# A change to a kernel

A Trainium2 kernel in raw Bass. Each change is traced through the code before it is run; then its result is given, and at the end why.

## The inputs

The reference program's inputs, by name, type and shape:

~~~text
x: float32 [10000, 512]
src: int32 [5000]
dst: int32 [5000]
edge_attr_64: float32 [5000, 64]
L0_gnn_W_e: float32 [64, 512]
L0_gnn_b_e: float32 [512]
L0_gnn_W1: float32 [512, 1024]
L0_gnn_b1: float32 [1024]
L0_gnn_g1: float32 [1024]
L0_gnn_beta1: float32 [1024]
L0_gnn_W2: float32 [1024, 512]
L0_gnn_b2: float32 [512]
L0_gnn_g2: float32 [512]
L0_gnn_beta2: float32 [512]
L0_gnn_eps: float32 []
L0_ffn_controller: float32 [512, 16, 4]
L0_ffn_f1: float32 [512, 16, 4, 32]
L0_ffn_f2: float32 [16, 4, 32, 512]
~~~

## The kernel

This version passes the check below. Parts that the changes do not touch are left out, as marked.

~~~python
import numpy as np
import concourse.bass as bass
from concourse import mybir
from contextlib import ExitStack
F32 = mybir.dt.float32
F32R = mybir.dt.float32r
I32 = mybir.dt.int32
ALU = mybir.AluOpType
ACT = mybir.ActivationFunctionType
AX = mybir.AxisListType
N, H = 10000, 512
E, ED = 5000, 64
P = 128
KH = H // P
F = 2 * H
KF = F // P
EPS = 1e-5
EP, ET = 125, 40
EW = 4
# ... lines 20 to 27 left out
RT = CW // SUB
GT = 16
NE, NS, FF = 16, 4, 32
ES = NE * NS
GB = P // GT
TB = 8
BW = TB * P
NB = -(-N // BW)
NT = -(-N // P)
TL = NT - (NB - 1) * TB
F2P = 4
QB = ES // GT
GH = GB // 2
HP = P // 2
UB = 3
def wait_apart(eng, met, *waits):
    found = [(sem, value if isinstance(value, int) else eng.to_reg(value)) for sem, value in waits]
    eng.wait_ge(*met)
    for sem, value in found:
        eng.wait_ge(sem, value)
def edge_aggregate(nc, sem, psum, ident, x, src, dst, edge_attr, W_e, b_e, agg, W1, w1, vectors, vec, w2):
    with ExitStack() as ctx:
        def sb(name, shape, dt=F32):
            return ctx.enter_context(nc.sbuf_tensor(name, shape, dt))
        zeros = sb("zeros", [P, ZC])
        web = sb("web", [ED + 1, H])
        before = sb("before", [P, EW * EP])
# ... lines 55 to 88 left out
        with nc.Block() as block:
# ... lines 90 to 146 left out
            def _(pool):
                nc.gpsimd.memset(scol[:, :], 0).then_inc(const, 1)
                nc.gpsimd.iota(dcol[:, :].rearrange("p (w i) -> p w i", i=EW), pattern=[[0, EN], [P, EW]], base=N,
                               channel_multiplier=1).then_inc(const, 1)
                nc.gpsimd.memset(before[:, :], 1.0).then_inc(const, 1)
                pool.wait_ge(const, 3)
                nc.gpsimd.affine_select(out=before[:, :], in_=before[:, :], compare_op=ALU.is_gt, fill=0.0,
                                        base=(EW - 1) * EP, pattern=[[-1, EW * EP]], channel_multiplier=1).then_inc(const, 1)
                nc.gpsimd.iota(trash[:, :], pattern=[[P, EW]], base=N, channel_multiplier=1,
                               allow_small_or_imprecise_dtypes=True).then_inc(const, 1)
# ... lines 157 to 267 left out
            def _(pe):
                def turn(w):
                    if w >= 1:
                        pe.wait_ge(etr, w)
                    for t in window(w):
                        j = t % EW
                        last = nc.tensor.transpose(tp[0:ED, j * EP:(j + 1) * EP], ea[:, t, :], ident[0:EP, 0:EP])
                    last.then_inc(tpr, 1)
                def spread(w):
                    if w >= 1:
                        pe.wait_ge(sl, EW * w)
                    for t in window(w):
                        j = t % EW
                        last = nc.tensor.transpose(drow[0:EP, j * EP:(j + 1) * EP], dcolf[0:EP, t:t + 1].to_broadcast([EP, EP]),
                                                   ident[0:EP, 0:EP])
                    last.then_inc(drp, 1)
# ... lines 284 to 291 left out
                def add_up(w):
                    pe.wait_ge(mlr, EW * (w + 1))
                    for t in window(w):
# ... lines 295 to 297 left out
                        for i in range(j, EW):
# ... lines 299 to 301 left out
                            last = nc.tensor.matmul(cps[t % 2][0:EP, :], pick, mlo[0:EP, s, :], start=False,
# ... lines 303 to 324 left out
def product(nc, out, w_hi, w_lo, a_hi, a_lo, chunks, m, ready=None):
    cols = slice(m * P, (m + 1) * P)
    for k in range(chunks):
# ... lines 328 to 331 left out
        last = nc.tensor.matmul(out, w_lo[:, k, cols], a_hi[:, k, :], start=False, stop=(k == chunks - 1))
    return last
def gnn_up(nc, sem, psum, ident, mhalf, x, agg, w1, vec, h1T, stats1, W2, w2):
    with ExitStack() as ctx:
        def sb(name, shape, dt=F32):
            return ctx.enter_context(nc.sbuf_tensor(name, shape, dt))
# ... lines 338 to 340 left out
        at = [sb(f"at{i}", [P, SUB, H]) for i in range(2)]
# ... lines 342 to 368 left out
        def static(c, least):
            return isinstance(c, int) and c < least
        with nc.Block() as block:
            @block.sync
            def _(sp):
                def load(c, b):
                    if not static(c, 2):
                        sp.wait_ge(hrd, (c - 1) * SUB)
                    for table, to, done in ((x, xt, ldx), (agg, at, lda)):
                        rows = table[span(c), :].rearrange("(j p) h -> p j h", p=RT)
# ... lines 379 to 404 left out
            def _(pool):
# ... lines 406 to 409 left out
                def body(c, b):
                    root(c, b)
                    if isinstance(c, int) and c <= 2:
                        half = range((c - 1) * KF // 2, c * KF // 2)
# ... lines 414 to 423 left out
            def _(dve):
# ... lines 425 to 454 left out
                def stats(c, b, m0, m1):
# ... lines 456 to 495 left out
            def _(pe):
                def turn(c, b):
                    if static(c, 1):
                        for j in range(SUB):
                            pe.wait_ge(hrd, j + 1)
                            for k in range(KH):
                                last = nc.tensor.transpose(tb[k][:, j * RT:(j + 1) * RT],
# ... lines 503 to 508 left out
                    for k in range(KH):
                        for j in range(SUB):
                            last = nc.tensor.transpose(tb[k][:, j * RT:(j + 1) * RT], ht[0:RT, j, k * P:(k + 1) * P],
# ... lines 512 to 527 left out
def norm_constants(nc, dve, pool_root, gam, bet, stats, mv, ve, rs, sc, sh, sems, n, rows):
# ... lines 529 to 536 left out
    nc.vector.tensor_tensor(rs[:, :], mv[:, :, 0], sc[:, :], ALU.mult).then_inc(tmr, 1)
    dve.wait_ge(tmr, 1)
    nc.vector.tensor_tensor(sh[:, :], bet[:, :], rs[:, :], ALU.subtract).then_inc(shr, 1)
def gnn_down(nc, sem, psum, mhalf, h1T, vec, w2, h2T, stats1, stats2):
    with ExitStack() as ctx:
        def sb(name, shape, dt=F32):
            return ctx.enter_context(nc.sbuf_tensor(name, shape, dt))
# ... lines 544 to 562 left out
        def static(c, least):
            return isinstance(c, int) and c < least
# ... lines 565 to 570 left out
        def half(c, b, of):
            return (c - b) * (of // 2) + of
        with nc.Block() as block:
# ... lines 574 to 603 left out
            def _(dve):
# ... lines 605 to 612 left out
                def stats(c, b):
# ... lines 614 to 618 left out
                stats(0, 0)
                with dve.Fori(1, NCH // 2) as it:
                    low(it * 2, 0)
                    stats(it * 2 - 1, 1)
                    low(it * 2 + 1, 1)
                    stats(it * 2, 0)
                stats(NCH - 1, 1)
                dve.wait_ge(str_, NCH * KH)
            @block.scalar
            def _(act):
                act.wait_ge(nrm[5], 1)
                def nonlinear(c, b):
                    if not static(c, 1):
                        act.wait_ge(ldh[b], half(c, b, 16) - (16 if b == 0 else 0))
                    if not static(c, 2):
                        act.wait_ge(mmr, (c - 1) * KH)
                    for k in range(KF):
                        if not static(c, 1):
                            act.wait_ge(lor, (c - 1) * KF + k + 1)
                        elif k % (KF // PIECES) == 0:
# ... lines 639 to 643 left out
                def evict(c, b):
                    if not static(c, 2):
                        act.wait_ge(sto[b], half(c, b, 16) - 16)
# ... lines 647 to 661 left out
            def _(pe):
                def multiply(c, b):
                    if not static(c, 1):
                        pe.wait_ge(lor, (c + 1) * KF)
                    for m in range(KH):
                        if not static(c, 2):
                            pe.wait_ge(evr, (c - 2) * KH + m + 1)
                        part = (lambda k: pe.wait_ge(lor, k + 1)) if static(c, 1) and m == 0 else None
                        product(nc, psum[4 * b + m][:, 0:CW], whi, wlo, ahi[b], alo[b], KF, m, part).then_inc(mmr, 1)
                chunks(pe, multiply)
def mixture(nc, sem, psum, ident, mhalf, x, h2T, x1d, vec, controller, f1, f2, out, stats2):
    with ExitStack() as ctx:
        def sb(name, shape, dt=F32):
# ... lines 675 to 684 stand in the diff
        sc, sh = sb("scale2", [P, KH]), sb("shift2", [P, KH])
        h2 = [sb(f"h2in{i}", [P, KH, 2 * P]) for i in range(2)]
        x1 = [sb(f"x1_{i}", [P, H]) for i in range(2)]
        st, mv = sb("st2", [P, 6]), sb("mvx", [P, 2])
        ve, rs = sb("vex", [P, 1]), sb("rsx", [P, 1])
# ... lines 690 to 713 stand in the diff
        ldh = [sem(f"h2_loaded{i}") for i in range(2)]
        ldx = [sem(f"x_loaded{i}") for i in range(2)]
        x1s = [sem(f"x1_stored{i}") for i in range(2)]
        ldb = [sem(f"x1_back_loaded{i}") for i in range(2)]
        ots = [sem(f"out_stored{i}") for i in range(2)]
        gr, t1, x1r = sem("g_ready"), sem("g_transposed"), sem("x1_ready")
        bst, bag, vpe, rst = sem("x1_stats"), sem("x1_meanvar"), sem("x1_var_eps"), sem("x1_rstd")
        xnr, xhr, xlr, t2, xTr = sem("xn2_ready"), sem("xn2_hi_r"), sem("xn2_lo_r"), sem("xn2_transposed"), sem("xn2T_ready")
        pnr = sem("perm_new_ready")
        lgp, lgr, mxr, pTr = sem("logits_psum"), sem("logits_ready"), sem("max_ready"), sem("permT_ready")
        ptp, pbr, yp, yr = sem("perm_transposed"), sem("perm_bd_ready"), sem("y_psum"), sem("y_ready")
# ... lines 725 to 731 stand in the diff
            if k * TB + j >= (NB - 1) * TB:
                j += (k - (NB - 1)) * TB
                return N - TL * P + j * P
            return k * BW + j * P
        def by2(t, par, of):
            return (t - par) * (of // 2) + of
        def blocks(eng, body):
            for k in range(NB + 1):
                body(k if k < NB else None, k - 1 if k > 0 else None)
        UNITS = TB * QB
        QE = NE // QB
        def exists(k, j):
# ... lines 744 to 749 stand in the diff
                yield "silu", (1, 0, KH)
                yield "turn_g", 0
# ... lines 752 to 788 stand in the diff
                        yield "sums", m
# ... lines 790 to 826 stand in the diff
            if front is not None:
                yield "inner", 0
        def relu(op, q, s, *more):
            return op(ibd[32 * s:32 * s + 32, QE * q:QE * q + QE, :, s, :],
                      bD[q % 2][32 * s:32 * s + 32, 0:QE * TB * GB].rearrange("p (e j g) -> p e j g", e=QE, g=GB), *more)
# ... lines 832 to 835 left out
        with nc.Block() as block:
            @block.sync
            def _(sp):
                def load_weights(i):
                    if i < KH:
                        sp.dma_start(f1s[:, i, :], f1[i * P:(i + 1) * P].rearrange("p e s f -> p (e s f)")).then_inc(wf1, 16)
                    elif i < KH + F2P:
                        es = slice((i - KH) * (NE // F2P), (i - KH + 1) * (NE // F2P))
                        sp.dma_start(f2s[:, es, :], f2[es].rearrange("e s f d -> (s f) e d")).then_inc(wf2, 16)
                def load_h(k, p):
                    pair = k * (TB // 2) + p
                    if not static(pair, 2):
                        sp.wait_ge(t1, (pair - 1) * 2)
                    width = min(2, tiles(k) - 2 * p) * P if p < TB // 2 else 2 * P
                    sp.dma_start(h2[p % 2][:, :, 0:width], h2T[:, :, bass.ds(row(k, 2 * p), width)].rearrange("m p n -> p m n"))\
                        .then_inc(ldh[p % 2], 16)
# ... lines 852 to 858 stand in the diff
                    sp.wait_ge(x1r, t + 1)
                    sp.dma_start(x1d[bass.ds(t * P, P), :], x1[j % 2][:, :]).then_inc(x1s[j % 2], 16)
                def load_back(kb, j):
                    t = kb * TB + j
                    sp.wait_ge(x1s[j % 2], by2(t, j % 2, 16))
                    if not static(t, 2):
                        sp.wait_ge(ots[j % 2], by2(t, j % 2, 16) - 16)
# ... lines 866 to 869 left out
                    sp.dma_start(out[bass.ds(row(kb, j), P), :], x1b[j % 2][:, :]).then_inc(ots[j % 2], 16)
                def body(k, kb):
                    if static(k, 1):
                        load_h(k, 0)
# ... lines 874 to 882 stand in the diff
                    for what, n in schedule(k, kb):
                        if what == "turn_g":
                            if n % 2 and exists(k, n + 3):
# ... lines 886 to 889 left out
                        if what == "norm" and exists(k, n + 2):
                            load_x(k, n + 2)
                        if what == "rows":
                            load_back(kb, n)
                        if what == "result":
                            store_out(kb, n)
                blocks(sp, body)
                for b in range(2):
                    sp.wait_ge(ots[b], 16 * ((NT + 1 - b) // 2))
            @block.gpsimd
            def _(pool):
                pool.wait_ge(nrm[1], 1)
                nc.gpsimd.tensor_tensor(rs2[:, :], ve2[:, :], mhalf[:, 0:KH], ALU.pow).then_inc(nrm[2], 1)
                nc.gpsimd.memset(ibd[:, :, :, :, :], 0.0).then_inc(cst, 1)
                nc.gpsimd.iota(pidx[:, :], pattern=[[0, 1]], base=0, channel_multiplier=1).then_inc(cst, 1)
                nc.gpsimd.iota(gid[:, :], pattern=[[1, GB]], base=0, channel_multiplier=0,
# ... lines 906 to 918 stand in the diff
                    nc.gpsimd.tensor_tensor(rs[:, :], ve[:, :], mhalf[:, 0:1], ALU.pow).then_inc(rst, 1)
# ... lines 920 to 962 stand in the diff
                    dve.wait_ge(t1, t + 1)
                    dve.wait_ge(ldx[j % 2], by2(t, j % 2, 16))
                    nc.vector.tensor_tensor(x1[j % 2][:, :], x1[j % 2][:, :], bA[:, :], ALU.add).then_inc(x1r, 1)
                def statistics(k, j):
                    t = k * TB + j
                    dve.wait_ge(x1r, t + 1)
                    nc.vector.bn_stats(st[:, :], x1[j % 2][:, :]).then_inc(bst, 1)
                    wait_apart(dve, (cstv, CONSTV), (bst, t + 1))
# ... lines 971 to 973 left out
                def normalize(k, j):
                    t = k * TB + j
                    dve.wait_ge(rst, t + 1)
                    if not static(t, 1):
                        dve.wait_ge(t2, t)
# ... lines 979 to 1005 stand in the diff
                    if not static(t, 1):
                        dve.wait_ge(fp, t * QB)
                    nc.vector.tensor_tensor(rbd[:, :, :], bA[:, :].rearrange("p (b t) -> p b t", t=P),
                                            mrt[:, :].unsqueeze(1).to_broadcast([P, QB, P]), ALU.mult).then_inc(rr, 1)
                def inter_low(kb, u):
                    q = unit_of(kb, u)
                    dve.wait_ge(ihr, q + 1)
                    if not static(q, QB):
                        dve.wait_ge(fp, q - QB + 1)
                    nc.vector.tensor_tensor(ilo[u % QB][:, :], bI[u % QB][:, :], ihi[u % QB][:, :].bitcast(F32),
                                            ALU.subtract).then_inc(ilr, 1)
                def result(kb, j):
                    t = kb * TB + j
                    dve.wait_ge(fp, (t + 1) * QB)
                    dve.wait_ge(ldb[j % 2], by2(t, j % 2, 16))
                    nc.vector.tensor_tensor(x1b[j % 2][:, :], bF[:, :], x1b[j % 2][:, :], ALU.add).then_inc(otr, 1)
                def body(k, kb):
                    for what, n in schedule(k, kb):
                        if what == "turn_g":
                            new_tile(k, n)
                        if what == "stats":
                            statistics(k, n)
                        if what == "norm":
                            normalize(k, n)
                        if what == "select":
                            select(k, n)
                        if what == "spread":
                            spread(k, n)
                        if what == "low":
                            inter_low(kb, n)
                        if what == "rows":
                            back_rows(kb, n)
                        if what == "result":
                            result(kb, n)
                        if what == "inner":
                            dve.wait_ge(inp, block_of(n, k, kb) * QB + n + 1)
# ... lines 1042 to 1045 left out
            def _(act):
                act.wait_ge(nrm[5], 1)
                def nonlinear(k, p, c0, c1):
                    pair = k * (TB // 2) + p
                    act.wait_ge(ldh[p % 2], by2(pair, p % 2, 16))
                    width = min(2, tiles(k) - 2 * p) * P if p < TB // 2 else 2 * P
# ... lines 1052 to 1054 left out
                def to_yT(k, j, c, r):
                    t = k * TB + j
                    act.wait_ge(yp, t * KH + c + r + 1)
                    nc.scalar.activation(yT[:, c:c + 2, :, j * GB + r * GH:j * GB + (r + 1) * GH],
                                         bY[c // 2][r][:, :].rearrange("p (c e g) -> p c e g", c=2, g=GH), ACT.Copy).then_inc(yr, 1)
                def body(k, kb):
                    for what, n in schedule(k, kb):
                        if what == "silu":
                            nonlinear(k, *n)
                        if what == "sums":
                            if n == 0 and not static(k, 1):
                                act.wait_ge(inp, k * QB)
# ... lines 1067 to 1069 left out
                        if what == "unit":
                            q = unit_of(kb, n)
                            act.wait_ge(ip, q + 1)
                            if not static(q, QB):
                                act.wait_ge(fp, q - QB + 1)
                            nc.scalar.activation(ihi[n % QB][:, :], bI[n % QB][:, :], ACT.Copy).then_inc(ihr, 1)
# ... lines 1076 to 1084 stand in the diff
                            for s in range(1, NS, 2):
                                relu(nc.scalar.activation, n, s, ACT.Relu).then_inc(ina, 1)
                blocks(act, body)
            @block.tensor
            def _(pe):
                def turn_g(k, kb, j):
                    t = k * TB + j
                    pe.wait_ge(gr, (k * (TB // 2) + j // 2 + 1) * KH)
# ... lines 1093 to 1099 stand in the diff
                    last.then_inc(t1, 1)
# ... lines 1101 to 1127 stand in the diff
                        pe.wait_ge(ina, k * QB * 2)
                    if not static(t, 1):
                        pe.wait_ge(yr, t * KH)
                    if kb is not None and not static(kb * TB + j, 1):
                        pe.wait_ge(otr, kb * TB + j)
                    for h in range(2):
                        if h and kb is not None:
                            pe.wait_ge(ilr, unit_of(kb, j * QB + 1) + 1)
                        done = {}
                        for c in (2 * h, 2 * h + 1):
                            for part in (xhi, xlo):
                                for r in range(2):
                                    rows = slice(r * HP, (r + 1) * HP)
# ... lines 1141 to 1157 stand in the diff
                    j, b, q = u // QB, u % QB, unit_of(kb, u)
                    if b < 2:
                        pe.wait_ge(yr, (k * TB + j if k is not None else NT) * KH)
                    if static(kb, 1) and u == 0:
                        pe.wait_ge(wf2, 16 * F2P)
                    if j == 0:
                        pe.wait_ge(inv, (kb * QB + b + 1) * 2)
                        pe.wait_ge(ina, (kb * QB + b + 1) * 2)
                    if not static(q, QB):
                        pe.wait_ge(ilr, q - QB + 1)
                    for i in range(NS):
                        e = QE * b + i
                        last = nc.tensor.matmul(bI[b][32 * i:32 * i + 32, :],
                                                ibd[:, e, j, :, :].rearrange("p s g -> p (s g)"), f2s[:, e, :],
                                                start=True, stop=True)
                    last.then_inc(ip, 1)
                def final(k, kb, j):
                    pe.wait_ge(rr, kb * TB + j + 1)
                    if not static(kb * TB + j, 1):
                        pe.wait_ge(otr, kb * TB + j)
                    pe.wait_ge(yr, min((k * TB + j) * KH + 2, NT * KH) if k is not None else NT * KH)
                    for b in range(QB):
                        pe.wait_ge(ilr, unit_of(kb, j * QB + b) + 1)
                        nc.tensor.matmul(bF[:, :], rbd[:, b, :], ihi[b][:, :], start=(b == 0), stop=False)
                        nc.tensor.matmul(bF[:, :], rbd[:, b, :], ilo[b][:, :], start=False, stop=(b == QB - 1))\
                            .then_inc(fp, 1)
                def inner(k, q):
                    if q == 0:
                        if static(k, 1):
                            pe.wait_ge(wf1, 16 * KH)
                        pe.wait_ge(yr, (k * TB + tiles(k)) * KH)
                    else:
                        if q == 1 and not static(k, 1):
                            pe.wait_ge(otr, k * TB)
                        if q >= 2:
                            pe.wait_ge(inv, (k * QB + q - 1) * 2)
                            pe.wait_ge(ina, (k * QB + q - 1) * 2)
                    for e in range(QE * q, QE * q + QE):
                        for c in range(KH):
                            for s in range(NS):
                                es = e * NS + s
                                last = nc.tensor.matmul(
# ... lines 1200 to 1202 left out
                    last.then_inc(inp, 1)
                def body(k, kb):
                    for what, n in schedule(k, kb):
                        if what == "turn_g":
                            turn_g(k, kb, n)
                        if what == "turn_x":
                            turn_x(k, n)
                        if what == "logits":
                            logits(k, n)
                        if what == "spread":
                            turn_p(k, n)
                        if what == "sums":
                            sums(k, kb, n)
                        if what == "rows":
                            rows(k, kb, n)
                        if what == "unit":
                            inter(k, kb, n)
                        if what == "final":
                            final(k, kb, n)
                        if what == "inner":
                            inner(block_of(n, k, kb), n)
                blocks(pe, body)
def gnn_mixture(nc, x, src, dst, edge_attr, W_e, b_e, W1, b1, g1, beta1, W2, b2, g2, beta2, eps,
                controller, f1, f2, out):
# ... lines 1227 to 1230 left out
    with ExitStack() as ctx:
        psum = [ctx.enter_context(nc.psum_tensor(f"bank{i}", [P, 512], F32)) for i in range(8)]
        ident = ctx.enter_context(nc.sbuf_tensor("ident", [P, P], F32))
        mhalf = ctx.enter_context(nc.sbuf_tensor("mhalf", [P, KF], F32))
        stats2 = ctx.enter_context(nc.sbuf_tensor("stats2", [P, KH, NCH * 6], F32))
        def sem(name):
            return ctx.enter_context(nc.semaphore(name))
# ... lines 1238 to 1241 left out
        with nc.Block() as block:
            @block.gpsimd
            def _(pool):
                nc.gpsimd.memset(ident[:, :], 0.0).then_inc(identity, 1)
                pool.wait_ge(identity, 1)
                nc.gpsimd.affine_select(out=ident[:, :], in_=ident[:, :], compare_op=ALU.not_equal, fill=1.0,
                                        base=0, pattern=[[-1, P]], channel_multiplier=1).then_inc(identity, 1)
# ... lines 1249 to 1254 left out
        with nc.sbuf_tensor("stats1", [P, KF, NCH * 6], F32) as stats1, ExitStack() as second:
            def split_buffers(ctx, name, chunks, width):
                return {part: ctx.enter_context(nc.sbuf_tensor(f"{name}_{part}", [P, chunks, width], F32R))
                        for part in ("hi", "lo")}
            w2 = split_buffers(second, "w2", KF, H)
            with ExitStack() as first:
# ... lines 1261 to 1264 left out
                edge_aggregate(nc, sem, psum, ident, x, src, dst, edge_attr, W_e, b_e, agg, W1, w1, vectors, vec, w2)
                gnn_up(nc, sem, psum, ident, mhalf, x, agg, w1, vec, h1T, stats1, W2, w2)
            gnn_down(nc, sem, psum, mhalf, h1T, vec, w2, h2T, stats1, stats2)
        mixture(nc, sem, psum, ident, mhalf, x, h2T, x1d, vec, controller, f1, f2, out, stats2)
# ... lines 1269 to 1286 left out
~~~

## The check

Each version is built for the chip and then run in the instruction-level simulator with its race detector on. The run must end, and the outputs must be finite and agree with the reference within bounds. A version can fail by a data race, a semaphore race, a deadlock, NaN or inf, wrong values, a read of memory that it has not written, or a refusal by the build. The simulator fills memory that was never written with NaN and refuses most reads of bytes that still belong to an earlier tile. The race detector takes semaphore waits and drains, with what follows from them, as order. Queue order serves between TensorE's matmuls and transposes, except in the row-tile case below; on another engine it does not order a compute instruction's write after an earlier compute instruction's read, whatever the distance. It also counts as data races, when nothing orders them, two engines on one PSUM bank and 32-partition quadrant, reads included; two matmuls from different row tiles of one tiling mode into one bank and quadrant; and two Pool instructions in which different Q7 cores both read or both write the same 16 partitions, the cores being counted from each operand's start partition. A wait on an engine's compute instruction covers its earlier compute instructions. Most reads of SBUF or PSUM bytes last written under another tensor's name are refused, padding included.

## Change 1, to the kernel above

~~~diff
--- before.py
+++ after.py
@@ -675,10 +675,10 @@
             return ctx.enter_context(nc.sbuf_tensor(name, shape, dt))
         f1s = sb("f1s", [P, KH, ES * FF])
         f2s = sb("f2s", [P, NE, H])
-        cts = sb("controller_s", [P, KH, 2 * ES])
+        cts = sb("controller_s", [P, KH, ES])
         yT = sb("yT", [P, KH, ES, TB * GB])
         ibd = sb("inner_bd", [P, NE, TB, NS, GB])
-        pT = sb("perm_T", [P, TB, P], F32R)
+        pT = sb("perm_T", [P, TB // 2, P], F32R)
         pn = [sb(f"perm_new{i}", [P, P], F32R) for i in range(2)]
         gc, bc = vec["g2"], vec["beta2"]
         mv2, ve2, rs2 = sb("mv2", [P, KH, 2]), sb("ve2", [P, KH]), sb("rs2", [P, KH])
@@ -690,24 +690,24 @@
         xn = sb("xn2", [P, H])
         xhi = [sb(f"xn2_hi{i}", [P, H], F32R) for i in range(2)]
         xlo = [sb(f"xn2_lo{i}", [P, H], F32R) for i in range(2)]
-        xT = sb("xn2_T", [P, KH, P])
+        xT = sb("xn2_T", [P, 2, KH, P])
         lg, mx = sb("logits", [P, P]), sb("logits_max", [P, GB])
         tie = sb("tie", [P, GT])
-        pbd = sb("perm_bd", [P, ES, GH], F32R)
+        pbd = sb("perm_bd", [P, 2, ES, GH], F32R)
         rbd = sb("back_bd", [P, QB, P], F32R)
         ihi = [sb(f"inter_hi{i}", [P, H], F32R) for i in range(QB)]
         ilo = [sb(f"inter_lo{i}", [P, H], F32R) for i in range(QB)]
         x1b = [sb(f"x1_back{i}", [P, H]) for i in range(2)]
-        rep = sb("rep", [P, QB * P], F32R)
-        eye = sb("eye", [P, ES], F32R)
+        rep = sb("rep", [P, 2, QB * P], F32R)
+        eye = sb("eye", [P, P], F32R)
         repf = x1b[0]
         pidx, pq = sb("pidx", [P, 1], I32), sb("pq", [P, 2], I32)
-        pqf = sb("pqf", [P, 2])
+        pqf = sb("pqf", [P, 4])
         gid, tgid = sb("gid", [P, GB]), x1b[1][:, 0:P]
         mtg, mrt = sb("mask_token_group", [P, GH]), sb("mask_row_token", [P, P])
         bA, bB, bD, bI = psum[0], psum[1], psum[2:4], psum[4:8]
         bY, bF = [bD, bI[0:2]], bD[1]
-        bL, bP = bB[:, 0:P], bB[:, 0:ES]
+        bL, bP = bB[:, 0:P], bB[:, 0:P]
         wctl, wf1, wf2 = sem("controller_loaded"), sem("f1_loaded"), sem("f2_loaded")
         nrm = [sem(n) for n in ("h2_agg", "h2_var_eps", "h2_rstd", "scale2_ready", "mean_scaled2", "shift2_ready")]
         cst, cstv = sem("ffn_const"), sem("ffn_const_v")
@@ -725,7 +725,8 @@
         inp, inv, ina = sem("inner_psum"), sem("inner_ready_v"), sem("inner_ready_a")
         rp, rr, ip, ihr, ilr = sem("r_psum"), sem("r_ready"), sem("inter_psum"), sem("inter_hi_r"), sem("inter_lo_r")
         fp, otr = sem("final_psum"), sem("out_ready")
-        CONSTV = GT + 8
+        CONSTV = GT + 10
+        CONSTP = 5
         def static(c, least):
             return isinstance(c, int) and c < least
         def row(k, j):
@@ -744,6 +745,8 @@
             return k is not None and k * TB + j < NT
         def tiles(k):
             return 0 if k is None else TL if k == NB - 1 else TB
+        def pair_size(k, p):
+            return 2 if exists(k, 2 * p + 1) else 1
         def schedule(front, back):
             if front is not None and static(front, 1):
                 yield "silu", (0, 0, KH)
@@ -752,37 +755,46 @@
                 yield "stats", 0
                 yield "norm", 0
                 yield "turn_x", 0
-                yield "logits", 0
                 yield "turn_g", 1
                 yield "stats", 1
+                yield "split", 0
+                yield "norm", 1
+                yield "turn_x", 1
+                yield "split", 1
+                yield "logits", 0
+                yield "turn_g", 2
+                yield "stats", 2
                 yield "select", 0
-                yield "norm", 1
+                yield "silu", (2, 0, KH // 2)
             for m in range(max(tiles(front), tiles(back))):
                 ahead, behind = m < tiles(front), m < tiles(back)
-                new, next_ = exists(front, m + 2), exists(front, m + 1)
+                new, next_ = exists(front, m + 3), exists(front, m + 2)
+                pair = m % 2 and exists(front, m + 1)
                 u = m * QB
-                if ahead:
-                    yield "spread", m
+                if ahead and m % 2 == 0:
+                    yield "spread", m // 2
                 if behind:
                     yield "rows", m
+                if m % 2 and exists(front, m - 1):
+                    yield "keep", m // 2
                 if behind and m == 0:
                     yield "inner", 1
                     yield "unit", u
                     yield "low", u
+                    if next_:
+                        yield "norm", m + 2
                     if new:
-                        yield "turn_g", m + 2
+                        yield "turn_g", m + 3
                     yield "inner", 2
                     yield "unit", u + 1
                     yield "low", u + 1
                     if new:
-                        yield "stats", m + 2
+                        yield "stats", m + 3
                     if next_:
-                        yield "turn_x", m + 1
+                        yield "turn_x", m + 2
                     yield "inner", 3
                     yield "unit", u + 2
                     yield "low", u + 2
-                    if next_:
-                        yield "logits", m + 1
                     yield "unit", u + 3
                     yield "low", u + 3
                     if ahead:
@@ -790,37 +802,38 @@
                 elif behind:
                     yield "unit", u
                     yield "low", u
+                    if next_:
+                        yield "norm", m + 2
                     yield "unit", u + 1
                     yield "low", u + 1
                     yield "unit", u + 2
                     yield "low", u + 2
                     yield "unit", u + 3
                     if new:
-                        yield "turn_g", m + 2
+                        yield "turn_g", m + 3
                     yield "low", u + 3
                     if new:
-                        yield "stats", m + 2
+                        yield "stats", m + 3
                     if next_:
-                        yield "turn_x", m + 1
+                        yield "turn_x", m + 2
                     if ahead:
                         yield "sums", m
+                else:
                     if next_:
-                        yield "logits", m + 1
-                else:
+                        yield "norm", m + 2
                     if new:
-                        yield "turn_g", m + 2
-                        yield "stats", m + 2
-                    if next_:
-                        yield "turn_x", m + 1
+                        yield "turn_g", m + 3
+                        yield "stats", m + 3
                     yield "sums", m
                     if next_:
-                        yield "logits", m + 1
+                        yield "turn_x", m + 2
                 if next_:
-                    yield "select", m + 1
-                if new:
-                    yield "norm", m + 2
-                if exists(front, m + 3 + (m + 1) % 2):
-                    yield "silu", ((m + 4) // 2, (m % 2) * KH // 2, (m % 2 + 1) * KH // 2)
+                    yield "split", m + 2
+                if pair:
+                    yield "logits", (m + 1) // 2
+                    yield "select", (m + 1) // 2
+                if exists(front, m + 4 + m % 2):
+                    yield "silu", ((m + 4 + m % 2) // 2, (1 - m % 2) * KH // 2, (2 - m % 2) * KH // 2)
                 if behind:
                     yield "final", m
                     yield "result", m
@@ -852,7 +865,7 @@
                 def load_x(k, j):
                     t = k * TB + j
                     if not static(t, 2):
-                        wait_apart(sp, (wctl, 32), (xnr, t - 1), (x1s[j % 2], by2(t, j % 2, 16) - 16))
+                        wait_apart(sp, (wctl, 16), (xnr, t - 1), (x1s[j % 2], by2(t, j % 2, 16) - 16))
                     sp.dma_start(x1[j % 2][:, :], x[bass.ds(row(k, j), P), :]).then_inc(ldx[j % 2], 16)
                 def store_x1(k, j):
                     t = k * TB + j
@@ -874,9 +887,7 @@
                         load_x(k, 0)
                         load_x(k, 1)
                         load_h(k, 1)
-                        for half in range(2):
-                            sp.dma_start(cts[:, :, half * ES:(half + 1) * ES],
-                                         controller.rearrange("(k p) e s -> p k (e s)", p=P)).then_inc(wctl, 16)
+                        sp.dma_start(cts[:, :, :], controller.rearrange("(k p) e s -> p k (e s)", p=P)).then_inc(wctl, 16)
                     if k is None:
                         for b in range(2):
                             sp.wait_ge(ots[b], 16 * (TB // 2) * (NB - 1))
@@ -906,13 +917,8 @@
                                allow_small_or_imprecise_dtypes=True).then_inc(cst, 1)
                 nc.gpsimd.iota(tgid[:, :], pattern=[[1, GB], [0, GT]], base=0, channel_multiplier=0,
                                allow_small_or_imprecise_dtypes=True).then_inc(cst, 1)
-                pool.wait_ge(cst, 4)
-                pool.wait_ge(cstv, 1)
-                nc.gpsimd.affine_select(out=repf[:, :], in_=repf[:, :], compare_op=ALU.is_ge, fill=0.0, base=0,
-                                        pattern=[[1, QB * P]], channel_multiplier=-GB).then_inc(cst, 1)
-                pool.wait_ge(cst, 5)
-                nc.gpsimd.affine_select(out=repf[:, :], in_=repf[:, :], compare_op=ALU.is_ge, fill=0.0, base=GB - 1,
-                                        pattern=[[-1, QB * P]], channel_multiplier=GB).then_inc(cst, 1)
+                nc.gpsimd.iota(repf[:, :], pattern=[[1, ES], [0, GB]], base=0, channel_multiplier=0,
+                               allow_small_or_imprecise_dtypes=True).then_inc(cst, 1)
                 def root(k, j):
                     t = k * TB + j
                     pool.wait_ge(vpe, t + 1)
@@ -920,43 +926,43 @@
                 def split(k, j):
                     t = k * TB + j
                     free = [] if static(t, 2) else [(yp, (t - 1) * KH)]
-                    wait_apart(pool, (cst, 6), (xnr, t + 1), *free)
+                    wait_apart(pool, (cst, CONSTP), (xnr, t + 1), *free)
                     nc.gpsimd.tensor_copy(xhi[j % 2][:, :], xn[:, :]).then_inc(xhr, 1)
                     pool.wait_ge(xhr, t + 1)
                     nc.gpsimd.tensor_tensor(xlo[j % 2][:, :], xn[:, :], xhi[j % 2][:, :].bitcast(F32),
                                             ALU.subtract).then_inc(xlr, 1)
-                def keep(k, j):
-                    t = k * TB + j
-                    free = [] if static(k, 1) else [(rp, t - TB + 1)]
-                    wait_apart(pool, (cst, 6), (pnr, t + 1), *free)
-                    nc.gpsimd.tensor_copy(pT[:, j, :], pn[j % 2][:, :].bitcast(F32)).then_inc(pTr, 1)
+                def keep(k, p):
+                    q = k * (TB // 2) + p
+                    free = [] if static(k, 1) else [(rp, 2 * q - TB + 2)]
+                    wait_apart(pool, (cst, CONSTP), (pnr, q + 1), *free)
+                    nc.gpsimd.tensor_copy(pT[:, p, :], pn[q % 2][:, :].bitcast(F32)).then_inc(pTr, 1)
                 def body(k, kb):
                     for what, n in schedule(k, kb):
-                        if what == "spread" and kb is None:
-                            keep(k, n)
-                        if what == "rows" and n < tiles(k):
+                        if what == "keep":
                             keep(k, n)
                         if what == "stats":
                             root(k, n)
-                        if what == "norm":
+                        if what == "split":
                             split(k, n)
                 blocks(pool, body)
             @block.vector
             def _(dve):
                 norm_constants(nc, dve, None, gc, bc, stats2, mv2, ve2, rs2, sc, sh, nrm, KH, None)
-                nc.vector.memset(repf[:, :], 1.0).then_inc(cstv, 1)
                 for t in range(GT):
                     nc.vector.memset(tie[:, t:t + 1], float(np.linspace(0.0, 1e-6, GT, dtype=np.float32)[t])).then_inc(cstv, 1)
-                nc.vector.tensor_copy(eye[:, :], ident[:, 0:ES]).then_inc(cstv, 1)
-                dve.wait_ge(cst, 6)
-                nc.vector.tensor_copy(rep[:, :], repf[:, :]).then_inc(cstv, 1)
+                nc.vector.tensor_copy(eye[:, :], ident[:, :]).then_inc(cstv, 1)
+                dve.wait_ge(cst, CONSTP)
                 nc.vector.tensor_scalar(pq[:, 0:1], pidx[:, :], 4, GH - 1, ALU.logical_shift_right, ALU.bitwise_and).then_inc(cstv, 1)
                 nc.vector.tensor_scalar(pq[:, 1:2], pidx[:, :], GB - 1, None, ALU.bitwise_and).then_inc(cstv, 1)
-                dve.wait_ge(cstv, GT + 5)
-                nc.vector.tensor_copy(pqf[:, :], pq[:, :]).then_inc(cstv, 1)
+                nc.vector.tensor_copy(pqf[:, 2:3], pidx[:, :]).then_inc(cstv, 1)
+                dve.wait_ge(cstv, GT + 4)
+                nc.vector.tensor_copy(pqf[:, 0:2], pq[:, :]).then_inc(cstv, 1)
+                nc.vector.tensor_scalar_add(pqf[:, 3:4], pqf[:, 2:3], -float(ES)).then_inc(cstv, 1)
                 dve.wait_ge(cstv, GT + 6)
                 nc.vector.tensor_scalar(mtg[:, :], gid[:, 0:GH], pqf[:, 0:1], None, ALU.is_equal).then_inc(cstv, 1)
                 nc.vector.tensor_scalar(mrt[:, :], tgid[:, :], pqf[:, 1:2], None, ALU.is_equal).then_inc(cstv, 1)
+                for i in range(2):
+                    nc.vector.tensor_scalar(rep[:, i, :], repf[:, :], pqf[:, 2 + i:3 + i], None, ALU.is_equal).then_inc(cstv, 1)
                 dve.wait_ge(cstv, CONSTV)
                 def new_tile(k, j):
                     t = k * TB + j
@@ -979,27 +985,28 @@
                         dve.wait_ge(xlr, t)
                     nc.vector.tensor_scalar(xn[:, :], x1[j % 2][:, :], mv[:, 0:1], rs[:, 0:1],
                                             ALU.subtract, ALU.mult).then_inc(xnr, 1)
-                def select(k, j):
-                    t = k * TB + j
-                    dve.wait_ge(lgp, t + 1)
-                    lg3 = lg[:, :].rearrange("p (g t) -> p g t", t=GT)
-                    nc.vector.tensor_tensor(lg3, bL.rearrange("p (g t) -> p g t", t=GT),
-                                            tie[:, :].unsqueeze(1).to_broadcast([P, GB, GT]), ALU.add).then_inc(lgr, 1)
-                    dve.wait_ge(lgr, t + 1)
-                    nc.vector.tensor_reduce(mx[:, :], lg3, AX.X, ALU.max).then_inc(mxr, 1)
-                    dve.wait_ge(mxr, t + 1)
-                    if not static(t, 2):
-                        dve.wait_ge(pTr, t - 1)
-                        dve.wait_ge(ptp, t - 1)
-                    nc.vector.tensor_tensor(pn[j % 2][:, :].rearrange("p (g t) -> p g t", t=GT), lg3,
-                                            mx[:, :].unsqueeze(2).to_broadcast([P, GB, GT]), ALU.is_equal).then_inc(pnr, 1)
-                def spread(k, j):
-                    t = k * TB + j
-                    dve.wait_ge(ptp, t + 1)
-                    if not static(t, 1):
-                        dve.wait_ge(yp, t * KH)
-                    nc.vector.tensor_tensor(pbd[:, :, :], bP.unsqueeze(2).to_broadcast([P, ES, GH]),
-                                            mtg[:, :].unsqueeze(1).to_broadcast([P, ES, GH]), ALU.mult).then_inc(pbr, 1)
+                def select(k, p):
+                    q, n = k * (TB // 2) + p, pair_size(k, p) * ES
+                    dve.wait_ge(lgp, q + 1)
+                    lg3 = lg[0:n, :].rearrange("p (g t) -> p g t", t=GT)
+                    nc.vector.tensor_tensor(lg3, bL[0:n, :].rearrange("p (g t) -> p g t", t=GT),
+                                            tie[0:n, :].unsqueeze(1).to_broadcast([n, GB, GT]), ALU.add).then_inc(lgr, 1)
+                    dve.wait_ge(lgr, q + 1)
+                    nc.vector.tensor_reduce(mx[0:n, :], lg3, AX.X, ALU.max).then_inc(mxr, 1)
+                    dve.wait_ge(mxr, q + 1)
+                    if not static(q, 2):
+                        dve.wait_ge(pTr, q - 1)
+                        dve.wait_ge(ptp, q - 1)
+                    nc.vector.tensor_tensor(pn[q % 2][0:n, :].rearrange("p (g t) -> p g t", t=GT), lg3,
+                                            mx[0:n, :].unsqueeze(2).to_broadcast([n, GB, GT]), ALU.is_equal).then_inc(pnr, 1)
+                def spread(k, p):
+                    q, n = k * (TB // 2) + p, pair_size(k, p)
+                    dve.wait_ge(ptp, q + 1)
+                    if not static(q, 1):
+                        dve.wait_ge(yp, 2 * q * KH)
+                    nc.vector.tensor_tensor(pbd[:, 0:n, :, :].rearrange("p a e g -> p (a e) g"),
+                                            bP[:, 0:n * ES].unsqueeze(2).to_broadcast([P, n * ES, GH]),
+                                            mtg[:, :].unsqueeze(1).to_broadcast([P, n * ES, GH]), ALU.mult).then_inc(pbr, 1)
                 def back_rows(kb, j):
                     t = kb * TB + j
                     dve.wait_ge(rp, t + 1)
@@ -1076,9 +1083,9 @@
                         if what == "turn_x":
                             t = k * TB + n
                             act.wait_ge(t2, t + 1)
-                            if not static(t, 1):
-                                act.wait_ge(lgp, t)
-                            nc.scalar.activation(xT[:, :, :], bB[:, :].rearrange("p (k n) -> p k n", n=P),
+                            if not static(t, 2):
+                                act.wait_ge(lgp, t // 2)
+                            nc.scalar.activation(xT[:, n % 2, :, :], bB[:, :].rearrange("p (k n) -> p k n", n=P),
                                                  ACT.Copy).then_inc(xTr, 1)
                         if what == "inner":
                             act.wait_ge(inp, block_of(n, k, kb) * QB + n + 1)
@@ -1093,7 +1100,7 @@
                     if not static(t, 1):
                         pe.wait_ge(x1r, t)
                     if kb is not None:
-                        pe.wait_ge(rr, kb * TB + j - 1)
+                        pe.wait_ge(rr, kb * TB + j - 2)
                     for c in range(KH):
                         last = nc.tensor.transpose(bA[:, c * P:(c + 1) * P],
                                                    h2[(j // 2) % 2][:, c, (j % 2) * P:(j % 2 + 1) * P], ident[:, :])
@@ -1101,27 +1108,31 @@
                 def turn_x(k, j):
                     t = k * TB + j
                     pe.wait_ge(xnr, t + 1)
-                    if not static(t, 1):
-                        pe.wait_ge(pbr, t)
+                    if t % 2:
+                        pe.wait_ge(xTr, t)
+                    elif not static(t, 1):
+                        pe.wait_ge(pbr, t // 2)
                     for c in range(KH):
                         last = nc.tensor.transpose(bB[:, c * P:(c + 1) * P], xn[:, c * P:(c + 1) * P], ident[:, :])
                     last.then_inc(t2, 1)
-                def logits(k, j):
-                    t = k * TB + j
-                    pe.wait_ge(xTr, t + 1)
-                    if static(t, 1):
-                        pe.wait_ge(wctl, 32)
+                def logits(k, p):
+                    q, n = k * (TB // 2) + p, pair_size(k, p)
+                    pe.wait_ge(xTr, 2 * q + n)
+                    if static(q, 1):
+                        pe.wait_ge(wctl, 16)
                         pe.wait_ge(cstv, CONSTV)
                     for c in range(KH):
-                        last = nc.tensor.matmul(bL, cts[:, c, :], xT[:, c, :], start=(c == 0), stop=(c == KH - 1))
+                        for i in range(n):
+                            last = nc.tensor.matmul(bL[i * ES:(i + 1) * ES, :], cts[:, c, :], xT[:, i, c, :],
+                                                    start=(c == 0), stop=(c == KH - 1))
                     last.then_inc(lgp, 1)
-                def turn_p(k, j):
-                    t = k * TB + j
-                    pe.wait_ge(pnr, t + 1)
-                    nc.tensor.matmul(bP, pn[j % 2][:, :], eye[:, :], start=True, stop=True).then_inc(ptp, 1)
+                def turn_p(k, p):
+                    q, n = k * (TB // 2) + p, pair_size(k, p) * ES
+                    pe.wait_ge(pnr, q + 1)
+                    nc.tensor.matmul(bP[:, 0:n], pn[q % 2][0:n, :], eye[0:n, 0:n], start=True, stop=True).then_inc(ptp, 1)
                 def sums(k, kb, j):
                     t = k * TB + j
-                    pe.wait_ge(pbr, t + 1)
+                    pe.wait_ge(pbr, t // 2 + 1)
                     pe.wait_ge(xlr, t + 1)
                     if j == 0 and not static(k, 1):
                         pe.wait_ge(inv, k * QB * 2)
@@ -1141,17 +1152,17 @@
                                     done[r] = nc.tensor.matmul(
                                         bY[h][r][:, (c % 2) * HP * GH:(c % 2 + 1) * HP * GH],
                                         part[j % 2][rows, c * P:(c + 1) * P],
-                                        pbd[rows, :, :].rearrange("p e g -> p (e g)"), start=part is xhi, stop=part is xlo)
+                                        pbd[rows, j % 2, :, :].rearrange("p e g -> p (e g)"), start=part is xhi, stop=part is xlo)
                         for r in range(2):
                             done[r].then_inc(yp, 1)
                 def rows(k, kb, j):
-                    if exists(k, j + 1):
-                        pe.wait_ge(x1r, k * TB + j + 2)
+                    if k is not None:
+                        pe.wait_ge(x1r, min(k * TB + j + 3, NT))
                     if not static(kb * TB + j, 1):
                         pe.wait_ge(rr, kb * TB + j)
-                    pe.wait_ge(pTr, kb * TB + j + 1)
+                    pe.wait_ge(pTr, (kb * TB + j) // 2 + 1)
                     for b in range(QB):
-                        last = nc.tensor.matmul(bA[:, b * P:(b + 1) * P], rep[:, b * P:(b + 1) * P], pT[:, j, :],
+                        last = nc.tensor.matmul(bA[:, b * P:(b + 1) * P], rep[:, j % 2, b * P:(b + 1) * P], pT[:, j // 2, :],
                                                 start=True, stop=True)
                     last.then_inc(rp, 1)
                 def inter(k, kb, u):
~~~

### Trace

1. The hunks, in order.
   - Tiles: `cts` halves to `[P, KH, ES]`, and `pT` to `[P, TB // 2, P]`. `xT` and `pbd` gain a dim of 2, `rep` becomes `[P, 2, 512]`, `eye` becomes `[P, P]`, `pqf` has 4 columns, and `bP` is 128 columns of bank 1.
   - Constants: `CONSTV = 26`, `CONSTP = 5`, new `pair_size`.
   - Schedule: `turn_g`/`stats` run three tiles ahead. `norm`, `turn_x` and the new `split` run two ahead. `logits`, `select`, `spread` and `keep` run once per pair. The `silu` halves shift.
   - SP: one controller DMA, `wctl` 16.
   - Pool: `repf` by iota instead of two affine_selects; `keep` per pair.
   - DVE: setup order, `select` and `spread` per pair.
   - ACT: `xT[n % 2]`, wait `lgp >= t // 2`.
   - PE: new waits in `turn_g`, `turn_x`, `logits`, `turn_p`, `sums`, `rows`.

2. Sizes: NT = 79, NB = 10, TL = 7, so there are 40 pairs and q = 39 holds only tile 78.
   - Growth in bytes per partition: cts −1024, pT −2048, xT +2048, pbd +1024, rep +2048, eye +256, pqf +8; net 2312.
   - Large mixture tiles: 32768+32768+1024+65536+16384+2048+1024+8192+4096+2048+4096+4096+4096+512+2048+2048+8192+8192+4096+4096+512+512 = 208384. Small ones, each rounded to 32, give 544, making 208928.
   - Outside: `ident` 512 and `mhalf` 32. `stats2` is 96·NCH, which is 1920 if CW is 500. The `vec` tiles are a few hundred at most.
   - That is near 211600 against about 208 KiB (224 KiB less the 16 KiB scratch the Trainium skill gives on its SBUF page). CW and `vec` are on unprinted lines, so the exact total cannot be closed; the printed figures fit.

3. Constants. Pool increments `cst` for ibd, pidx, gid, tgid and repf: 5 = CONSTP. DVE's `cstv`: 16 ties, eye 17, pq 18 and 19, `pqf[:, 2:3]` 20. `wait_ge(cstv, GT + 4)` is 20, covering both pq and column 2. Next come 21 and 22, and `GT + 6` is 22. Then mtg 23, mrt 24, rep 25 and 26 = CONSTV.
   - The Pool wait on `cstv` 1 went with the DVE memset of `repf`; iota now writes all 512 columns itself.
   - Values: `repf[p, 8e+g] = e`. `rep[:, 0]` is 1 where e = p and `rep[:, 1]` where e = p−64. The old pair of selects gave e = p too.
   - `repf` is `x1b[0]`. A load there follows a store of x1, which follows `x1r`, which DVE issues after its wait on CONSTV.

4. Does bank 1 have an unordered pair? Writers and readers for pair q are turn_x(2q), ACT, turn_x(2q+1), ACT, logits, select, turn_p, spread.
   - Odd t waits `xTr >= t`. Logits wait `xTr >= 2q + n`. turn_p waits `pnr >= q + 1`, which also covers the earlier read of bL. Even t waits `pbr >= t // 2`, meaning spread q−1.
   - At m = 4 of a block, spread 2 comes first and turn_x(6) then needs `pbr` 4k+3, which spread 2 gives. For tile 78, `pbr >= 39` comes from q = 38.
   - Logits write partitions 0–63 and 64–127 with K = 128: one row tile, different column tiles. `start` at c = 0 clears only the quadrants written, so interleaving the two groups is sound.

5. Could `xT`, `lg`, `mx`, `pn` or `pbd` be overwritten early?
   - `xT[t % 2]` waits `lgp >= t // 2`: at t = 2, logits 0.
   - `lg` for q: logits q follows turn_x(2q), which waited for spread q−1, a DVE instruction after every read of the old `lg` and `mx`.
   - `pn[q % 2]` waits `pTr` and `ptp >= q−1`. Both belong to q−2.
   - `pbd` waits `yp >= 2q·KH`, all sums through tile 2q−1.

6. `keep` at odd m: `rp >= 2q − 6`. For q = 4 (block 1, m = 1) this is 2, given by rows 0 and 1; `rows` precedes `keep` in that iteration. For q = 39, m = 7 with back = 8: 72, and rows(8, 7) is the 72nd. `exists(9, 6)` holds, so `keep` runs there even though `ahead` is false; rows of tile 78 wait `pTr >= 40`, and 40 keeps exist.
   - The last `keep` copies all 128 rows of `pn[1]` while select wrote 64. The other rows hold q = 37's finite values, and `rep[:, 0]` is zero on partitions 64 up. No error results.

7. Bank 0: turn_g(m+3) waits `rr >= kb·8 + m + 1`, so back_rows m has read. rows m waits `x1r >= k·8 + m + 3`, tile m+2, added one iteration earlier; the prologue supplies three tiles for m = 0 of block 0, and `min(..., NT)` holds the last block at 79.

8. The single buffers `xn`, `mv`, `rs`. norm t waits `t2 >= t` and `xlr >= t`. turn_x and split of t−1 sit in the previous iteration. Next stats(m+3) follow norm(m+2) and turn_g(m+3) in all three branches, and `dve.wait_ge(x1r, t + 1)` covers that norm. root waits `vpe`, later still.
   - split t waits `yp >= (t−1)·KH`: split(m+2) needs sums m, same iteration. sums m needs split m, two iterations back. No cycle.

9. silu: the prologue gives `gr` 10; m = 0 adds the second half of pair 2, so 12, which turn_g(4) at m = 1 needs. m = 1 and 2 make pair 3 for turn_g(6) at m = 3. m = 7 makes half of pair 6, loaded at turn_g 9 if the partly unprinted call keeps its index; block k+1's m = 0 finishes it. From block 8, pair 6 is tiles 76 and 77, so width 256 is right.

10. load_x(m+4) now precedes turn_g(m+3) on SP. It waits `xnr` of tile m+2 and the store of tile m+2. The norm depends on nothing that SP issues later, so this queue does not stall itself. Lines 886–889 are left out; weight loads and stores stand partly there and are not guessed at.

11. The last pair: `turn_p` uses `pn[0:64]` and `eye[0:64, 0:64]`, writing 64 columns; spread reads `n * ES` = 64. sums(78) takes `pbd[:, 0]`, since j = 6. Nothing unwritten is read.

12. No fault was found on the printed lines. The riskiest access is turn_x into bank 1 while the spread still reads it; `pe.wait_ge(pbr, t // 2)` closes it. Remaining doubts are the tight space and the left-out SP lines. The forecast is that the version passes.

Verdict before the run: it passes the check (chance of passing: 83 in 100).

### Result

The version passed the check. It also gave the right result on a Trainium2 chip.

## Why change 1 passed

A near version failed with a data race:

~~~text
RaceCondition: Serialization hazard (Pool instruction with Q7 core 4 reading SBUF partitions 64-79 then Pool instruction with Q7 core 0 reading SBUF partitions 64-79): the earlier instruction is Pool instruction #162 and engine Pool is only synchronized with Pool instructions through #161 when the current instruction issues; two Q7 cores both reading, or both writing, the same 16 SBUF partitions at the same time can corrupt data and hang the Pool engine (seen on trn2 hardware). Make the Pool engine wait for the earlier instruction's completion before it issues the current one.
Earlier instruction:
[cut]
~~~

From that version to this one (the hunks that bear on the fault; 4 others are left out):

~~~diff
--- before.py
+++ after.py
@@ -679,5 +679,5 @@
         yT = sb("yT", [P, KH, ES, TB * GB])
         ibd = sb("inner_bd", [P, NE, TB, NS, GB])
-        pT = sb("perm_T", [P, TB, P], F32R)
+        pT = sb("perm_T", [P, TB // 2, P], F32R)
         pn = [sb(f"perm_new{i}", [P, P], F32R) for i in range(2)]
         gc, bc = vec["g2"], vec["beta2"]
@@ -699,9 +699,9 @@
         ilo = [sb(f"inter_lo{i}", [P, H], F32R) for i in range(QB)]
         x1b = [sb(f"x1_back{i}", [P, H]) for i in range(2)]
-        rep = sb("rep", [P, QB * P], F32R)
+        rep = sb("rep", [P, 2, QB * P], F32R)
         eye = sb("eye", [P, P], F32R)
         repf = x1b[0]
-        pidx, pq = sb("pidx", [P, 1], I32), sb("pq", [P, 3], I32)
-        pqf = sb("pqf", [P, 3])
+        pidx, pq = sb("pidx", [P, 1], I32), sb("pq", [P, 2], I32)
+        pqf = sb("pqf", [P, 4])
         gid, tgid = sb("gid", [P, GB]), x1b[1][:, 0:P]
         mtg, mrt = sb("mask_token_group", [P, GH]), sb("mask_row_token", [P, P])
@@ -774,8 +774,8 @@
                 if ahead and m % 2 == 0:
                     yield "spread", m // 2
-                if ahead:
-                    yield "keep", m
                 if behind:
                     yield "rows", m
+                if m % 2 and exists(front, m - 1):
+                    yield "keep", m // 2
                 if behind and m == 0:
                     yield "inner", 1
@@ -933,10 +932,9 @@
                     nc.gpsimd.tensor_tensor(xlo[j % 2][:, :], xn[:, :], xhi[j % 2][:, :].bitcast(F32),
                                             ALU.subtract).then_inc(xlr, 1)
-                def keep(k, j):
-                    t = k * TB + j
-                    free = [] if static(k, 1) else [(rp, t - TB + 1)]
-                    wait_apart(pool, (pz, 1), (pnr, t // 2 + 1), *free)
-                    rows = slice(j % 2 * ES, (j % 2 + 1) * ES)
-                    nc.gpsimd.tensor_copy(pT[rows, j, :], pn[t // 2 % 2][rows, :].bitcast(F32)).then_inc(pTr, 1)
+                def keep(k, p):
+                    q = k * (TB // 2) + p
+                    free = [] if static(k, 1) else [(rp, 2 * q - TB + 2)]
+                    wait_apart(pool, (cst, CONSTP), (pnr, q + 1), *free)
+                    nc.gpsimd.tensor_copy(pT[:, p, :], pn[q % 2][:, :].bitcast(F32)).then_inc(pTr, 1)
                 def body(k, kb):
                     for what, n in schedule(k, kb):
@@ -957,11 +955,13 @@
                 nc.vector.tensor_scalar(pq[:, 0:1], pidx[:, :], 4, GH - 1, ALU.logical_shift_right, ALU.bitwise_and).then_inc(cstv, 1)
                 nc.vector.tensor_scalar(pq[:, 1:2], pidx[:, :], GB - 1, None, ALU.bitwise_and).then_inc(cstv, 1)
-                nc.vector.tensor_scalar(pq[:, 2:3], pidx[:, :], ES - 1, None, ALU.bitwise_and).then_inc(cstv, 1)
+                nc.vector.tensor_copy(pqf[:, 2:3], pidx[:, :]).then_inc(cstv, 1)
                 dve.wait_ge(cstv, GT + 4)
-                nc.vector.tensor_copy(pqf[:, :], pq[:, :]).then_inc(cstv, 1)
-                dve.wait_ge(cstv, GT + 5)
+                nc.vector.tensor_copy(pqf[:, 0:2], pq[:, :]).then_inc(cstv, 1)
+                nc.vector.tensor_scalar_add(pqf[:, 3:4], pqf[:, 2:3], -float(ES)).then_inc(cstv, 1)
+                dve.wait_ge(cstv, GT + 6)
                 nc.vector.tensor_scalar(mtg[:, :], gid[:, 0:GH], pqf[:, 0:1], None, ALU.is_equal).then_inc(cstv, 1)
                 nc.vector.tensor_scalar(mrt[:, :], tgid[:, :], pqf[:, 1:2], None, ALU.is_equal).then_inc(cstv, 1)
-                nc.vector.tensor_scalar(rep[:, :], repf[:, :], pqf[:, 2:3], None, ALU.is_equal).then_inc(cstv, 1)
+                for i in range(2):
+                    nc.vector.tensor_scalar(rep[:, i, :], repf[:, :], pqf[:, 2 + i:3 + i], None, ALU.is_equal).then_inc(cstv, 1)
                 dve.wait_ge(cstv, CONSTV)
                 def new_tile(k, j):
@@ -1161,7 +1161,7 @@
                     if not static(kb * TB + j, 1):
                         pe.wait_ge(rr, kb * TB + j)
-                    pe.wait_ge(pTr, kb * TB + j + 1)
+                    pe.wait_ge(pTr, (kb * TB + j) // 2 + 1)
                     for b in range(QB):
-                        last = nc.tensor.matmul(bA[:, b * P:(b + 1) * P], rep[:, b * P:(b + 1) * P], pT[:, j, :],
+                        last = nc.tensor.matmul(bA[:, b * P:(b + 1) * P], rep[:, j % 2, b * P:(b + 1) * P], pT[:, j // 2, :],
                                                 start=True, stop=True)
                     last.then_inc(rp, 1)
~~~

The version holds because each printed Pool compute operand starts at partition 0. `keep` copies whole pairs with `nc.gpsimd.tensor_copy(pT[:, p, :], pn[q % 2][:, :].bitcast(F32))`, so core k meets the same 16 partitions there as in `split` and `root`. The half that belongs to tile j is then chosen on TensorE by `rep[:, j % 2, ...]`, which is zero on the other half's partitions.

In the near version `keep` ran per tile on `rows = slice(j % 2 * ES, (j % 2 + 1) * ES)`. For odd j the operand starts at partition 64, so core 0 reads 64-79. An earlier start-0 Pool instruction reads 64-79 with core 4. The message names those cores and partitions, and says that Pool was synchronized only through #161 while the earlier instruction is #162.

The cut message does not name the pair. It is likely the subtract of `split` (#162), after its copy (#161) whose completion `pool.wait_ge(xhr, t + 1)` awaits, against the odd `keep`. That `keep` waited only on `pz`, `pnr` and, after the first block, `rp`; none of these need cover the subtract.

The deciding rule, two Q7 cores both reading the same 16 partitions with no completion wait between, comes from the message. The Trainium skill's GPSIMD page adds that consecutive Pool instructions are no barrier between cores.

The trace in hindsight. The forecast was right. Step 6 came nearest: it saw that `keep` copies all 128 rows and that `rep[:, 0]` is zero on partitions 64 up, which makes the full copy harmless. No step counted Q7 cores from an operand's start partition, so the near version's hazard was never weighed, and step 12 named bank 1 as the riskiest place instead. Steps 2, 9 and 10 leaned in part on left-out lines: CW and `vec`, the index of the `h2` load, and the SP lines in the schedule loop. The pass settles those doubts, the tight space included.

To carry over. When a Pool copy is cut to part of the partitions, count its Q7 cores from the operand's start partition and require a completion wait or an explicit drain after any earlier Pool instruction in which other cores read the same 16 partitions that it reads, or write the same 16 that it writes. Where the earlier Pool operands start at partition 0 too, copying from partition 0 and masking the unwanted half in a later matmul avoids the need, provided the extra rows are already written in that tile and finite.
